# A change to a kernel

A Trainium2 kernel in raw Bass. Each change is traced through the code before it is run; then its result is given, and at the end why.

## The inputs

From the reference program:

~~~python
kernel_name = 'mk_macaron_d1_jaxref_r8_8a7b65'
~~~

The reference program's inputs, by name, type and shape:

~~~text
L0_attn_x: float32 [8, 512, 128]
L0_attn_miu_x: float32 [1, 1, 128]
L0_attn_lambda_: float32 [5, 1, 1, 128]
L0_attn_A_lora: float32 [128, 160]
L0_attn_B_lora: float32 [5, 32, 128]
L0_attn_td_miu: float32 [1, 1, 128]
L0_attn_td_A: float32 [128, 64]
L0_attn_td_B: float32 [64, 128]
L0_attn_u: float32 [2, 64]
L0_attn_Wr: float32 [128, 128]
L0_attn_Wk: float32 [128, 128]
L0_attn_Wv: float32 [128, 128]
L0_attn_Wg: float32 [128, 128]
L0_attn_Wo: float32 [128, 128]
L0_attn_gn_gamma: float32 [128]
L0_attn_gn_beta: float32 [128]
L0_ffn_ln1_w: float32 [128]
L0_ffn_ln1_b: float32 [128]
L0_ffn_w_qkv: float32 [128, 384]
L0_ffn_w_proj: float32 [128, 128]
L0_ffn_ln2_w: float32 [128]
L0_ffn_ln2_b: float32 [128]
L0_ffn_gate_w: float32 [128, 8]
L0_ffn_gate_b: float32 [8]
L0_ffn_w1: float32 [8, 128, 512]
L0_ffn_w2: float32 [8, 512, 128]
~~~

## The kernel

This version passes the check below. Parts that the changes do not touch are left out, as marked.

~~~python
from contextlib import ExitStack
import concourse.bass as bass
from concourse import mybir
F32 = mybir.dt.float32
BF16 = mybir.dt.bfloat16
I32 = mybir.dt.int32
ALU = mybir.AluOpType
ACT = mybir.ActivationFunctionType
AX_X = mybir.AxisListType.X
ds = bass.ds
P = 128
B, T = 8, 512
TOK = B * T
NT = TOK // P
TPB = T // P
# ... lines 16 to 26 stand in the diff
SLOTS = TOK // P + E
EPS = 1e-5
RING = 4
SL = 8
ST = NT // SL
SW = ST * P
def own(nc, name):
    return f"{name}_{nc.next_id()}"
class Phase(ExitStack):
# ... lines 36 to 38 left out
    def semaphore(self, name):
        self.semaphores.append(self.nc.alloc_semaphore(own(self.nc, name)))
# ... lines 41 to 46 left out
def wait_apart(eng, passed, *waits):
    for sem, value in waits:
        eng.wait_ge(sem, value)
    eng.sem_inc(passed, 1)
def pipeline(eng, count, stages, step, unroll=2):
    peeled = -(-(stages + stages % 2 + 2) // unroll) * unroll
    for j in range(peeled):
        step(j, j % unroll, lambda k, j=j: j >= k)
    with eng.Fori(peeled // unroll, count // unroll) as turn:
        for i in range(unroll):
            step(unroll * turn + i, i, lambda k: True)
    for j in range(count, count + stages):
        step(j, j % unroll, lambda k, j=j: j - k < count)
def after(eng, sem, j, back=0, per=1):
    if not isinstance(j, int) or j - back >= 0:
        eng.wait_ge(sem, (j - back + 1) * per)
def after_same_parity(eng, sem, j, i, back=0, per=16):
    if not isinstance(j, int) or j - back >= 0:
        eng.wait_ge(sem, (j - back - i) * (per // 2) + per)
class LayerNorm:
    def __init__(self, nc, ctx, name, tiles, eps, width=P, bufs=1):
        self.nc, self.tiles, self.eps, self.width, self.bufs = nc, tiles, eps, width, bufs
        def sb(what, shape, dt=F32):
            return ctx.enter_context(nc.sbuf_tensor(own(nc, f"{name}_{what}"), shape, dt))
# ... lines 71 to 75 left out
        def sem(what):
            return ctx.semaphore(f"{name}_{what}")
# ... lines 78 to 85 left out
    def center(self, vec, n, src, i=0):
        v = self.nc.vector
        v.tensor_reduce(self.total[:], src, AX_X, ALU.add).then_inc(self.mean_step, 1)
        vec.wait_ge(self.mean_step, 2 * n + 1)
        v.tensor_scalar(self.mean[:], self.total[:], 1.0 / self.width, None, ALU.mult).then_inc(self.mean_step, 1)
# ... lines 91 to 93 left out
        v.tensor_tensor(self.centered[i][:], src, self.wide(self.mean[:]), ALU.subtract).then_inc(self.is_centered, 1)
# ... lines 95 to 97 left out
    def variance(self, vec, n, i=0):
# ... lines 99 to 102 left out
        v.tensor_reduce(self.square_sum[:], self.square[:], AX_X, ALU.add).then_inc(self.sum_step, 1)
# ... lines 104 to 111 left out
    def scale(self, pool, n, dst, i=0, *waits):
        self.power_(pool, n, i)
        wait_apart(pool, self.passed, (self.pool_step, n + 1), *waits)
        self.nc.gpsimd.tensor_tensor(dst, self.centered[i][:], self.wide(self.rstd[:, i, :]), ALU.mult).then_inc(self.done, 1)
    def scale_on_vector(self, vec, n, dst, i=0):
        vec.wait_ge(self.pool_step, n + 1)
        self.nc.vector.tensor_tensor(dst, self.centered[i][:], self.wide(self.rstd[:, i, :]), ALU.mult).then_inc(self.done, 1)
    def wait_done(self, eng, n):
        eng.wait_ge(self.done, n + 2)
    def done_free(self, eng, n):
        eng.wait_ge(self.done, n + 1)
def slices_of(x_dram):
    return x_dram.rearrange("b t c -> (b t) c").rearrange("(n p) c -> p n c", p=P)
def tiles_of(dram):
    return dram.rearrange("(n p) c -> p n c", p=P)
def load_constants(nc, ctx, d, x_all, padding, xs):
    s = {}
    def sb(name, shape, dt=F32):
        s[name] = ctx.enter_context(nc.sbuf_tensor(own(nc, name), shape, dt))
        return s[name]
    def column(name):
        return d["L0_ffn_" + name].rearrange("(c a) -> c a", a=1)
    first = [(sb("ident", [P, P]), d["ident"]), (sb("w_qkv", [P, 3 * P]), d["w_qkv"]),
             (sb("ln1_w", [P, 1]), column("ln1_w")), (sb("ln1_b", [P, 1]), column("ln1_b"))]
    rest = [(sb("w_proj", [P, P]), d["L0_ffn_w_proj"]),
# ... lines 137 to 145 left out
    for name in ("WkT", "WvT", "WrT", "WgT", "WoT"):
        rest.append((sb(name, [P, P]), d[name]))
    rest += [(sb("A_lora", [P, 5 * LORA]), d[a + "A_lora"]), (sb("td_A", [P, HS]), d[a + "td_A"]),
# ... lines 149 to 151 left out
             (sb("u", [P, 1]), d[a + "u"].rearrange("h (n a) -> (h n) a", a=1)),
             (sb("gn_w", [P, 1]), d[a + "gn_gamma"].rearrange("(c a) -> c a", a=1)),
             (sb("gn_b", [P, 1]), d[a + "gn_beta"].rearrange("(c a) -> c a", a=1)),
             (sb("level_masks", [P, DIAG_LEVELS + 1, BLOCK], I32), d["level_masks"])]
# ... lines 156 to 162 stand in the diff
    cast = ctx.semaphore("ident_cast")
    zeros_set, zeroed = ctx.semaphore("zeros_set"), ctx.semaphore("zeroed")
    x_slices = slices_of(d["L0_attn_x"])
    def load_rest(sp):
        with sp.Fori(1, SL // 2) as pair:
            for i in range(2):
                sp.wait_ge(s["x_loaded"][i], 16 * pair)
                here = ds((2 * pair + i) * ST, ST)
                sp.dma_start(x_all[:, here, :], x_slices[:, here, :]).then_inc(s["x_loaded"][i], 16)
        for dst, src in rest:
            sp.dma_start(dst[:], src).then_inc(rest_loaded, 16)
        for f in range(4):
            at = slice(f * LORA, (f + 1) * LORA)
            sp.dma_start(s["B_lora"][at, f, :], d[a + "B_lora"][f]).then_inc(rest_loaded, 16)
# ... lines 177 to 179 left out
    def wait_rest(sp):
        sp.wait_ge(rest_loaded, 16 * (len(rest) + 4))
        sp.wait_ge(zeroed, 16 * 2 * (SLOTS // (NT // 4)))
    with nc.Block() as block:
        @block.sync
        def _(sp):
            for dst, src in first:
                sp.dma_start(dst[:], src).then_inc(loaded, 16)
            for i in range(2):
                here = slice(i * ST, (i + 1) * ST)
                sp.dma_start(x_all[:, here, :], x_slices[:, here, :]).then_inc(s["x_loaded"][i], 16)
            sp.wait_ge(loaded, 16 * len(first))
            sp.wait_ge(zeros_set, 3)
# ... lines 193 to 201 stand in the diff
            nc.gpsimd.memset(padding[:, 0:NT // 4, 0:P], 0.0).then_inc(zeros_set, 1)
            nc.gpsimd.memset(padding[:, 0:NT // 4, P:], float(TOK)).then_inc(zeros_set, 1)
    return s, load_rest, wait_rest
def qkv_phase(nc, ps, s, x_all, z_all, v_all, qd, kd, load=None):
    with Phase(nc) as ctx:
        def sb(name, shape, dt=F32):
            return ctx.enter_context(nc.sbuf_tensor(own(nc, name), shape, dt))
        sems = []
        def sem(name):
            x = ctx.semaphore(name)
            sems.append(x)
            return x
        def sbs(name, shape, dt=F32):
            return [sb(f"{name}{i}", shape, dt) for i in range(2)]
        def sem(name):
            return ctx.semaphore(name)
# ... lines 218 to 228 stand in the diff
        with nc.Block() as block:
            @block.sync
            def _(sp):
                def step(j, i, present):
                    o = 1 - i
                    if present(3):
# ... lines 235 to 241 stand in the diff
                for k in "qk":
                    for i in range(2):
                        sp.wait_ge(stored[k][i], 16 * SL // 2)
                if load is not None:
                    load[1](sp)
            @block.vector
            def _(vec):
                v = nc.vector
                def step(j, i, present):
                    o = 1 - i
                    if present(0):
                        if load is not None:
                            after_same_parity(vec, s["x_loaded"][i], j, i)
                        lna.center(vec, j, x_all[:, ds(j * ST, ST), :], i)
                    if present(1):
                        lna.wait_done(vec, j - 1)
                        lnb.center(vec, j - 1, z_all[:, ds((j - 1) * ST, ST), :], o)
# ... lines 259 to 267 stand in the diff
                        lnb.variance(vec, j - 1, o)
                pipeline(vec, SL, 3, step)
            @block.scalar
            def _(act):
                a = nc.scalar
                def step(j, i, present):
                    o = 1 - i
                    if present(3):
                        for k in "qk":
                            after(act, made[k], j, 3)
                            after_same_parity(act, stored[k][o], j - 3, o, 2)
                            a.activation(parts[k][o][:, 0, :], psX[k][o], ACT.Copy).then_inc(high[k], 1)
# ... lines 280 to 287 left out
                                     scale=s["ln1_w"][:, 0:1]).then_inc(h_ready, 1)
                    if present(3):
                        after(act, made["v"], j, 3)
                        if isinstance(j, int) and j == 3:
# ... lines 292 to 301 stand in the diff
                g = nc.gpsimd
                def step(j, i, present):
                    o = 1 - i
                    if present(0):
                        lna.scale(pool, j, z_all[:, ds(j * ST, ST), :], i)
# ... lines 307 to 321 stand in the diff
                def step(j, i, present):
                    o = 1 - i
# ... lines 324 to 330 stand in the diff
                        for q in range(ST):
                            last = t.matmul(psV[o][:, q * P:(q + 1) * P], hT[o][:, q * P:(q + 1) * P],
                                            s["w_qkv"][:, 2 * P:], start=True, stop=True)
                        last.then_inc(made["v"], 1)
                    if present(2):
                        lnb.wait_done(pe, j - 2)
                        for q in range(ST):
                            last = t.transpose(psT[i][:, q * P:(q + 1) * P], zn[i][:, q, :], s["ident"][:])
                        last.then_inc(turned, 1)
                pipeline(pe, SL, 3, step)
def attention_phase(nc, ps, s, v_all, y_all, qd, kd):
    with Phase(nc) as ctx:
        def sb(name, shape, dt=F32):
# ... lines 344 to 361 stand in the diff
        s_ready, s_read = sem("s_ready"), sem("s_read")
        e_ready, e_read = sem("e_ready"), sem("e_read")
        pv_unit = sem("pv_unit")
        split_step, split_done, rows_turned, rows_kept, rows_placed = (
# ... lines 366 to 385 stand in the diff
            with eng.Fori(1, B - 1) as b:
                for g in range(NG):
                    step(b, g, False, False)
            for g in range(NG):
                step(B - 1, g, False, True)
        with nc.Block() as block:
# ... lines 392 to 410 stand in the diff
                        sp.wait_ge(e_ready, GROUP * TPB * (NG * b + g - NG + 1))
                        load_group(b, g)
            @block.gpsimd
# ... lines 414 to 447 stand in the diff
                place(0, 0, 1)
                split_max(1, 1)
                def step(b, g, first, last):
                    if not (last and g == NG - 1):
                        place((g + 1) % NG, (g + 1) % 2, NG * b + g + 2)
                    if not first or g > 0:
                        bb, gg = (b, g - 1) if g else (b - 1, NG - 1)
                        if not last or g == 0:
                            pool.wait_ge(pv_unit, TPB * (NG * b + g))
                            stage(bb + 1, gg)
                    if not (last and g >= NG - 2):
                        split_max(g % 2, NG * b + g + 2)
                bodies(pool, step)
# ... lines 461 to 495 stand in the diff
                    g2, b2 = (g + 2) % NG, (b if g < 2 else b + 1)
                    for u in range(TPB):
                        if u == 0:
                            pe.wait_ge(rows_placed, PLACED * (G + 1))
# ... lines 500 to 581 stand in the diff
                        "p q (h d) -> p q h d", h=GROUP), o[:, :, :, 0:DK],
# ... lines 583 to 599 stand in the diff
    with Phase(nc) as ctx:
        def sb(name, shape, dt=F32):
            return ctx.enter_context(nc.sbuf_tensor(own(nc, name), shape, dt))
        def sem(name):
            return ctx.semaphore(name)
        def sbs(name, shape, dt=F32):
            return [sb(f"{name}{i}", shape, dt) for i in range(2)]
        ln = LayerNorm(nc, ctx, "ln2", ST, EPS, bufs=2)
        y_in, normed = sbs("y_in", [P, ST, P]), sbs("normed", [P, ST, P])
        yT, h2T, x1 = sbs("yT", [P, SW]), sbs("h2T", [P, SW]), sb("x1", [P, ST, P])
# ... lines 610 to 615 left out
        with nc.Block() as block:
            @block.sync
            def _(sp):
                def step(j, i, present):
                    o = 1 - i
                    if present(0):
                        after(sp, y_turned, j, 2)
                        sp.dma_start(y_in[i][:], y_all[:, ds(j * ST, ST), :]).then_inc(y_loaded[i], 16)
                    if present(2):
                        ln.wait_done(sp, j - 2)
                        sp.dma_start(y_all[:, ds((j - 2) * ST, ST), :], normed[i][:]).then_inc(norm_stored[i], 16)
                pipeline(sp, SL, 2, step)
                for i in range(2):
                    sp.wait_ge(norm_stored[i], 16 * SL // 2)
# ... lines 630 to 662 left out
            def _(act):
                a = nc.scalar
                def step(j, i, present):
                    o = 1 - i
                    if present(0):
                        after(act, y_turned, j)
                        after(act, projected, j, 2)
                        a.activation(yT[i][:], psY[i], ACT.Copy).then_inc(y_kept, 1)
# ... lines 671 to 679 left out
            def _(vec):
# ... lines 681 to 701 left out
                vec.wait_ge(logits_kept, SL)
                vec.wait_ge(halved, SL)
# ... lines 704 to 712 left out
def route_phase(nc, ps, s, rows, logits, slot, expert, xs):
    with Phase(nc) as ctx:
        def sb(name, shape, dt=F32):
            return ctx.enter_context(nc.sbuf_tensor(own(nc, name), shape, dt))
        def sem(name):
            return ctx.semaphore(name)
        best, first = sb("best", [P, NT]), sb("first", [P, NT])
# ... lines 720 to 724 left out
        step, one_hot_ready, ranked, slots_ready, scattered, numbered = (
            sem("step"), sem("one_hot_ready"), sem("ranked"), sem("slots_ready"), sem("scattered"), sem("numbered"))
        rank = ps[:, 0, 0:NT * E]
        count = ps[:, 0, NT * E:2 * NT * E]
        c = s["counts"]
        with nc.Block() as block:
            @block.vector
            def _(vec):
                v = nc.vector
                v.tensor_copy(rows[:, :, P:], s["token"][:].unsqueeze(2)).then_inc(numbered, 1)
# ... lines 735 to 748 left out
                v.tensor_copy(slot_f[:], first[:]).then_inc(one_hot_ready, 1)
# ... lines 750 to 775 left out
            def _(pe):
# ... lines 777 to 780 left out
                t.matmul(count, s["ones"][:], hot, start=True, stop=True).then_inc(ranked, 1)
            @block.gpsimd
            def _(pool):
                pool.wait_ge(slots_ready, 1)
                pool.wait_ge(numbered, 1)
                for i in range(NT):
                    pool.indirect_dma_start(xs, bass.IndirectOffsetOnAxis(ap=slot[:, i:i + 1], axis=0),
                                            rows[:, i, :], None).then_inc(scattered, 16)
                pool.wait_ge(scattered, 16 * NT)
def expert_phase(nc, ps, s, expert, xs, ys):
    with Phase(nc) as ctx:
        def sb(name, shape, dt=F32):
            return [ctx.enter_context(nc.sbuf_tensor(own(nc, f"{name}{i}"), shape, dt)) for i in range(2)]
        def sem(name):
            return ctx.semaphore(name)
# ... lines 796 to 800 left out
        x_loaded = [sem(f"x_loaded{i}") for i in range(RING)]
# ... lines 802 to 805 left out
        psX, psH, psT, psY = ([ps[:, 2 * k + i, :] for i in range(2)] for k in range(4))
        with nc.Block() as block:
# ... lines 808 to 884 left out
            def _(pool):
                def step(j, slot, present):
                    out_slot = (slot - 3) % RING
                    if present(2):
                        tile, at = j - 2, (slot - 2) % RING
# ... lines 890 to 901 left out
def combine_phase(nc, x_all, y_all, ys, out):
    with Phase(nc) as ctx:
        y_loaded = [ctx.semaphore(f"y_loaded{j}") for j in range(SL)]
        added, stored = ctx.semaphore("added"), ctx.semaphore("stored")
# ... lines 906 to 929 left out
class Signal:
    def __init__(self, nc, ctx, name, per=1):
        self.sem, self.per = ctx.semaphore(name), per
    def wait(self, eng, b, k=None):
        eng.wait_ge(self.sem, self.per * b + (self.per if k is None else k) + 1)
    def at(self, b, k=None):
# ... lines 936 to 940 left out
LORA = 32
NH, HS = 2, 64
BLOCK = 32
# ... lines 944 to 946 left out
def turn_phase(nc, ps, s, x_all, y_all, ys, zT):
    with Phase(nc) as ctx:
# ... lines 949 to 951 left out
        added, turned, kept, zero = (ctx.semaphore(n) for n in ("added", "r_turned", "r_kept", "r_zero"))
# ... lines 953 to 997 left out
                            last = nc.tensor.transpose(ps[:, i, q * P:(q + 1) * P], normed[i][:, q, :], s["ident"][:])
                        last.then_inc(turned, 1)
                pipeline(pe, SL, 0, step)
def recurrence_phase(nc, ps, s, x_all, zT):
    with Phase(nc) as ctx:
        def sb(name, shape, dt=F32):
            return ctx.enter_context(nc.sbuf_tensor(own(nc, "r_" + name), shape, dt))
        def two(name, shape, dt=F32):
# ... lines 1006 to 1079 left out
        with nc.Block() as block:
            @block.vector
            def _(vec):
                v = nc.vector
                def next_xm(b, i):
                    x = zT[:, ds(b, 1), 1:].rearrange("p a t -> p (a t)")
                    before = zT[:, ds(b, 1), 0:T].rearrange("p a t -> p (a t)")
# ... lines 1087 to 1151 left out
                def scan_state(b, i):
                    kv_made.wait(vec, b)
                    for c in range(1, TPB):
                        for h in range(NH):
                            at = slice(h * HS, (h + 1) * HS)
# ... lines 1157 to 1230 left out
            def _(act):
# ... lines 1232 to 1241 left out
                def mix_rate(b, i):
                    w_made.wait(act, b)
                    decay_ready.free(act, b)
                    a.activation(rate[:], ps[:, W_BANK, :], ACT.Exp, bias=s["td_miu"][:, 0:1]).then_inc(rate_ready.sem, 1)
# ... lines 1246 to 1249 left out
                    a.activation(decay[i][:], rate[:], ACT.Exp, scale=-1.0).then_inc(decay_ready.sem, 1)
                def mix_k(b, i):
# ... lines 1252 to 1257 left out
                    a.activation(k0[i][:], ps[:, K_BANK, :], ACT.Copy).then_inc(k_kept.sem, 1)
                def mix_v(b, i):
                    v_made.wait(act, b)
                    a.activation(v_rows[i][:].rearrange("p c w -> p (c w)"), ps[:, V_BANK, :], ACT.Copy).then_inc(v_kept.sem, 1)
                def mix_r(b, i):
                    r_made.wait(act, b)
                    a.activation(q0[i][:], ps[:, R_BANK, :], ACT.Copy).then_inc(r_kept.sem, 1)
# ... lines 1265 to 1268 left out
                def mix_chain(b, i):
                    for l in range(LEVELS):
# ... lines 1271 to 1279 left out
                        a.activation(k_factor[l][:, :, 0], pairs[:, :, 1], ACT.Copy).then_inc(factors.sem, 1)
                def scan_keys(b, i):
                    kT_made.wait(act, b)
                    kv_made.free(act, b)
                    a.activation(kT[:].rearrange("p c w -> p (c w)"), ps[:, KT_BANK, :], ACT.Copy).then_inc(kT_kept.sem, 1)
# ... lines 1285 to 1288 left out
                    for at, to in ((slice(0, 32), slice(32, 64)), (slice(64, 96), slice(96, 128)), (slice(0, 64), slice(64, 128))):
                        a.activation(aT[at, :, :, to], far[at, :, :, to], ACT.Copy).then_inc(far_kept.sem, 1)
                    level_kept.wait(act, b)
                    for q in range(P // BLOCK):
                        at = slice(q * BLOCK, (q + 1) * BLOCK)
                        a.activation(aT[at, :, :, at], diag[at, :, :, :], ACT.Copy).then_inc(near_kept.sem, 1)
# ... lines 1295 to 1299 left out
            def _(pe):
                t = nc.tensor
                def project(b, bank, weights, f, made, rows=P):
                    mixed_ready.wait(pe, b, f + 1)
                    t.matmul(ps[0:rows, bank, :], weights, mixed[f][:], start=True, stop=True).then_inc(made.sem, 1)
# ... lines 1305 to 1349 left out
                def level(b, i, l):
# ... lines 1351 to 1360 left out
                    for c in range(TPB):
                        for block_ in range(P // BLOCK):
                            for h in range(NH):
                                at = slice(h * HS, (h + 1) * HS)
# ... lines 1365 to 1372 left out
                def scan_far(b, i):
                    bank = LEVEL_BANK
                    for half in (BLOCK, 2 * BLOCK):
                        l = 5 if half == BLOCK else 6
                        wait_apart(pe, passed["pe"], q_next.at(b, l), k_next.at(b, l), level_kept.at(b))
                        q, k = qx[l % 2], kx[l % 2]
                        for c in range(TPB):
                            for first in range(0, P, 2 * half):
                                for h in range(NH):
                                    at = slice(h * HS, (h + 1) * HS)
# ... lines 1383 to 1413 left out
                def tail_turn(b, i):
                    gn.wait_done(pe, b)
                    for c in range(TPB):
                        last = t.transpose(ps[:, YT_BANK, c * P:(c + 1) * P], yn[:, c, :], s["ident"][:])
# ... lines 1418 to 1433 left out
ORDER = (("scan", "start"), ("mix", "lora"), ("tail", "norm"), ("scan", "level1"), ("mix", "shift0"),
         ("mix", "mixed0"), ("scan", "level2"), ("mix", "shift1"), ("tail", "turn"), ("mix", "mixed1"),
# ... lines 1436 to 1439 left out
def program(nc, d, out):
    with Phase(nc) as ctx:
        def sb(name, shape, dt=F32):
            return ctx.enter_context(nc.sbuf_tensor(own(nc, name), shape, dt))
        ps = ctx.enter_context(nc.psum_tensor("ps", [P, 8, 512], F32))
# ... lines 1445 to 1452 stand in the diff
        logits, slot, expert = sb("logits", [P, NT, E]), sb("slot", [P, NT], I32), sb("expert", [P, SLOTS], I32)
        def ffn(copy, load=None):
            with ExitStack() as inner:
                v_all = inner.enter_context(nc.sbuf_tensor(own(nc, "v_all"), [P, NT, H, DK + 1], F32))
                qkv_phase(nc, ps, s, x_all, z_all, v_all, qd, kd, load)
                attention_phase(nc, ps, s, v_all, y_all, qd, kd)
            project_phase(nc, ps, s, x_all, z_all, y_all, logits)
            route_phase(nc, ps, s, rows, logits, slot, expert, xs[copy])
            expert_phase(nc, ps, s, expert, xs[copy], ys)
        ffn(0, load)
        with ExitStack() as inner:
            zT = inner.enter_context(nc.sbuf_tensor("zT", [P, B, T + 1], F32))
# ... lines 1465 to 1471 left out
def kernel(**inputs):
# ... lines 1473 to 1478 left out
    def give(name, a):
        a = _np.ascontiguousarray(a)
        arrays[f"in_{name}"] = a
        d[name] = nc.dram_tensor(f"in_{name}", a.shape, _mybir.dt.from_np(a.dtype), kind="ExternalInput").ap()
# ... lines 1483 to 1506 left out
~~~

## The check

Each version is built for the chip and then run in the instruction-level simulator with its race detector on. The run must end, and the outputs must be finite and agree with the reference within bounds. A version can fail by a data race, a semaphore race, a deadlock, NaN or inf, wrong values, a read of memory that it has not written, or a refusal by the build. The simulator fills memory that was never written with NaN and refuses most reads of bytes that still belong to an earlier tile. The race detector takes semaphore waits and drains, with what follows from them, as order. Queue order serves between TensorE's matmuls and transposes, except in the row-tile case below; on another engine it does not order a compute instruction's write after an earlier compute instruction's read, whatever the distance. It also counts as data races, when nothing orders them, two engines on one PSUM bank and 32-partition quadrant, reads included; two matmuls from different row tiles of one tiling mode into one bank and quadrant; and two Pool instructions in which different Q7 cores both read or both write the same 16 partitions, the cores being counted from each operand's start partition. A wait on an engine's compute instruction covers its earlier compute instructions. Most reads of SBUF or PSUM bytes last written under another tensor's name are refused, padding included.

## Change 1, to the kernel above

~~~diff
--- before.py
+++ after.py
@@ -16,11 +16,13 @@
 H, DK = 16, 8
 GROUP = 4
 NG = H // GROUP
-SPLITS = 3
+F32R = mybir.dt.float32r
+SPLITS = 2
 ROWS = SPLITS * SPLITS * DK
-MAXROW = 96
+ZEROROW = ROWS
+MAXROW = ZEROROW + 1
 STACK = MAXROW + SPLITS
-TWO_ONES = 1.0 + 0x3F80 * 2.0 ** -23
+HALF = 64
 VW = 32
 E, HID = 8, 512
 HC = HID // P
@@ -156,7 +158,6 @@
     sb("B_lora", [P, 4, P])
     sb("gn_w_half", [P, 1])
     sb("gn_b_half", [P, 1])
-    sb("ident16", [P, P], BF16)
     sb("ones", [P, P])
     loaded, rest_loaded = ctx.semaphore("constants_loaded"), ctx.semaphore("rest_loaded")
     s["x_loaded"] = [ctx.semaphore("x_loaded0"), ctx.semaphore("x_loaded1")]
@@ -193,9 +194,8 @@
         @block.vector
         def _(vec):
             vec.wait_ge(loaded, 16 * len(first))
-            nc.vector.tensor_copy(s["ident16"][:], s["ident"][:]).then_inc(cast, 1)
             nc.vector.memset(s["ones"][:], 1.0).then_inc(cast, 1)
-            vec.wait_ge(cast, 2)
+            vec.wait_ge(cast, 1)
         @block.gpsimd
         def _(pool):
             nc.gpsimd.memset(s["B_lora"][:], 0.0).then_inc(zeros_set, 1)
@@ -218,11 +218,10 @@
         lna = LayerNorm(nc, ctx, "lna", ST, EPS, bufs=2)
         lnb = LayerNorm(nc, ctx, "lnb", ST, EPS, bufs=2)
         zn, hT = sbs("zn", [P, ST, P]), sbs("hT", [P, SW])
-        parts = {k: sbs(k + "_parts", [P, SPLITS, SW], BF16) for k in "qk"}
-        rest = {k: sbs(k + "_rest", [P, SW]) for k in "qk"}
+        parts = {k: sbs(k + "_parts", [P, SPLITS, SW], F32R) for k in "qk"}
         ones_set, turned, h_ready = sem("ones_set"), sem("turned"), sem("h_ready")
         made = {k: sem(k + "_made") for k in "qkv"}
-        high, mid, low, diff = ({k: sem(k + w) for k in "qk"} for w in ("_high", "_mid", "_low", "_diff"))
+        high, low = ({k: sem(k + w) for k in "qk"} for w in ("_high", "_low"))
         v_kept, stored = sem("v_kept"), {k: [sem(k + "_stored0"), sem(k + "_stored1")] for k in "qk"}
         psT, psV = [ps[:, i, :] for i in range(2)], [ps[:, 6 + i, :] for i in range(2)]
         psX = {"q": [ps[:, 2 + i, :] for i in range(2)], "k": [ps[:, 4 + i, :] for i in range(2)]}
@@ -235,7 +234,7 @@
                         for k, dram in (("q", qd), ("k", kd)):
                             after(sp, low[k], j, 3)
                             sp.dma_start(dram.rearrange("(c i) h t -> (i h) c t", i=DK)[:, :, ds((j - 3) * SW, SW)],
-                                         parts[k][o][:]).then_inc(stored[k][o], 16)
+                                         parts[k][o][:].bitcast(F32)).then_inc(stored[k][o], 16)
                 if load is not None:
                     load[0](sp)
                 pipeline(sp, SL, 3, step)
@@ -259,9 +258,8 @@
                     if present(3):
                         for k in "qk":
                             after(vec, high[k], j, 3)
-                            after(vec, low[k], j, 5)
-                            v.tensor_tensor(rest[k][o][:], psX[k][o], parts[k][o][:, 0, :],
-                                            ALU.subtract).then_inc(diff[k], 1)
+                            v.tensor_tensor(parts[k][o][:, 1, :], psX[k][o], parts[k][o][:, 0, :].bitcast(F32),
+                                            ALU.subtract).then_inc(low[k], 1)
                     if present(0):
                         lna.variance(vec, j, i)
                     if present(1):
@@ -292,10 +290,6 @@
                             act.wait_ge(ones_set, 1)
                         a.activation(v_all[:, ds((j - 3) * ST, ST), :, 0:DK],
                                      psV[o].rearrange("p (t h d) -> p t h d", h=H, d=DK), ACT.Copy).then_inc(v_kept, 1)
-                    if present(3):
-                        for k in "qk":
-                            after(act, diff[k], j, 3)
-                            a.activation(parts[k][o][:, 1, :], rest[k][o][:], ACT.Copy).then_inc(mid[k], 1)
                 pipeline(act, SL, 3, step)
             @block.gpsimd
             def _(pool):
@@ -307,15 +301,10 @@
                     if present(1):
                         free = [] if isinstance(j, int) and j < 3 else [(turned, j - 2)]
                         lnb.scale(pool, j - 1, zn[o][:], o, *free)
-                    if present(3):
-                        for k in "qk":
-                            after(pool, mid[k], j, 3)
-                            g.tensor_tensor(parts[k][o][:, 2, :], rest[k][o][:], parts[k][o][:, 1, :],
-                                            ALU.subtract).then_inc(low[k], 1)
                 lna.start(pool)
                 lnb.start(pool)
                 g.memset(v_all[:, :, :, DK:], 1.0).then_inc(ones_set, 1)
-                pipeline(pool, SL, 3, step)
+                pipeline(pool, SL, 1, step)
             @block.tensor
             def _(pe):
                 t = nc.tensor
@@ -324,7 +313,7 @@
                     if present(3):
                         after(pe, h_ready, j, 3)
                         for m, k in enumerate("qk"):
-                            after(pe, diff[k], j, 5)
+                            after(pe, low[k], j, 5)
                             t.matmul(psX[k][o], s["w_qkv"][:, m * P:(m + 1) * P], hT[o][:],
                                      start=True, stop=True).then_inc(made[k], 1)
                         after(pe, v_kept, j, 5)
@@ -344,18 +333,19 @@
             return ctx.enter_context(nc.sbuf_tensor(own(nc, name), shape, dt))
         def sem(name):
             return ctx.semaphore(name)
-        qs = [sb(f"q_stack{i}", [P, GROUP, T], BF16) for i in range(NG)]
-        ks = [sb(f"k_stack{i}", [P, GROUP, T], BF16) for i in range(NG)]
+        PAIRS = GROUP // 2
+        qs = [sb(f"q_stack{i}", [P, PAIRS, T], F32R) for i in range(NG)]
+        ks = [sb(f"k_stack{i}", [P, PAIRS, T], F32R) for i in range(NG)]
         vs = [sb(f"v_stack{i}", [P, TPB, GROUP, VW]) for i in range(NG)]
         probs = [sb(f"probs{i}", [P, GROUP, T]) for i in range(2)]
-        maxima = [sb(f"maxima{i}", [P, GROUP, TPB]) for i in range(2)]
-        neg_rest = sb("neg_rest", [P, GROUP * TPB])
-        neg_parts = sb("neg_parts", [P, SPLITS, GROUP * TPB], BF16)
-        max_rows = [sb(f"max_rows{i}", [SPLITS * GROUP * TPB, P], BF16) for i in range(2)]
+        maxima = [sb(f"maxima{i}", [P, 2, PAIRS, TPB]) for i in range(2)]
+        NMAX = 2 * SPLITS * PAIRS * TPB
+        neg_wide = sb("neg_wide", [P, P], F32R)
+        neg_parts = neg_wide[:, 0:NMAX].rearrange("p (e a m) -> p e a m", e=2, a=SPLITS)
+        max_rows = [sb(f"max_rows{i}", [P, P], F32R) for i in range(2)]
         oT = sb("oT", [P, T])
         inv = sb("inv", [P, TPB, GROUP])
-        k_zeroed, k_set = [sem("k_zeroed0"), sem("k_zeroed1")], [sem("k_set0"), sem("k_set1")]
-        q_set, v_set = sem("q_set"), sem("v_set")
+        k_set, q_set, v_set = sem("k_set"), sem("q_set"), sem("v_set")
         loaded = [sem(f"stack_loaded{i}") for i in range(NG)]
         pool_passed, pe_passed = sem("pool_passed"), sem("pe_passed")
         v_staged = sem("v_staged")
@@ -366,20 +356,26 @@
             sem("split_step"), sem("split_done"), sem("rows_turned"), sem("rows_kept"), sem("rows_placed"))
         o_kept, o_turned, inv_ready, o_done = sem("o_kept"), sem("o_turned"), sem("inv_ready"), sem("o_done")
         psS = ps[:, 0:4, :]
-        psE = ps[:, 4:6, :]
-        psO = [ps[:, 6, :], ps[:, 7, :]]
-        NMAX = GROUP * TPB
-        PER_LOAD = 16 * (2 * SPLITS + SPLITS - 1)
-        PLACED = 16
-        def in_pairs(stack):
-            return stack.rearrange("p h t -> p (h t)").bitcast(F32)
-        def set_keys(eng, engine, half):
-            stacks = ks[2 * half:2 * half + 2]
-            for stack in stacks:
-                engine.memset(in_pairs(stack[:]), 0.0).then_inc(k_zeroed[half], 1)
-            eng.wait_ge(k_zeroed[half], 2)
-            for stack in stacks:
-                engine.memset(in_pairs(stack[MAXROW:STACK, :, :]), TWO_ONES).then_inc(k_set[half], 1)
+        RINGS, FIRST_RING = 3, 4
+        psO = ps[:, 7, :]
+        PER_LOAD = 16 * 12
+        PLACED = 16 * 2
+        E_ORDER = (1, 0, 3, 2)
+        RING = []
+        for u in range(TPB):
+            RING += [("e", u, 0), ("e", u, 1)]
+            if u == 1:
+                RING.append(("o",))
+            if u == 2:
+                RING.append(("m",))
+            RING += [("e", u, 2), ("e", u, 3)]
+        assert len(RING) % RINGS == 0
+        def ring(*user):
+            return ps[:, FIRST_RING + RING.index(user) % RINGS, :]
+        def half(h):
+            return slice(HALF * (h % 2), HALF * (h % 2) + STACK)
+        def score_rows(h):
+            return slice(HALF * (h % 2), HALF * (h % 2) + MAXROW)
         def bodies(eng, step):
             for g in range(NG):
                 step(0, g, True, False)
@@ -392,19 +388,18 @@
             @block.sync
             def _(sp):
                 def load_group(b, g):
-                    heads = slice(g * GROUP, (g + 1) * GROUP)
-                    for a in range(SPLITS):
-                        row = a * SPLITS * DK
-                        for st, dram, turn in ((qs, qd, 0), (ks, kd, a)):
-                            first = (SPLITS - turn) * DK
-                            sp.dma_start(st[g][row:row + first, :, :],
-                                         dram[turn * DK:, heads, ds(b * T, T)]).then_inc(loaded[g], 16)
-                            if turn:
-                                sp.dma_start(st[g][row + first:row + SPLITS * DK, :, :],
-                                             dram[0:turn * DK, heads, ds(b * T, T)]).then_inc(loaded[g], 16)
+                    def rows(dram, first, count, e):
+                        heads = dram.rearrange("c (n p e) t -> c n p e t", p=PAIRS, e=2)
+                        return heads[first:first + count, g, :, e, ds(b * T, T)]
+                    for e in range(2):
+                        for a in range(SPLITS):
+                            row = HALF * e + a * SPLITS * DK
+                            sp.dma_start(qs[g][row:row + SPLITS * DK, :, :].bitcast(F32),
+                                         rows(qd, 0, SPLITS * DK, e)).then_inc(loaded[g], 16)
+                            for at in (row, row + DK):
+                                sp.dma_start(ks[g][at:at + DK, :, :].bitcast(F32),
+                                             rows(kd, a * DK, DK, e)).then_inc(loaded[g], 16)
                 for g in range(NG):
-                    sp.wait_ge(q_set, g + 1)
-                    sp.wait_ge(k_set[g // 2], g % 2 + 1)
                     load_group(0, g)
                 with sp.Fori(1, B) as b:
                     for g in range(NG):
@@ -414,34 +409,30 @@
             def _(pool):
                 g_ = nc.gpsimd
                 for i in range(NG):
-                    g_.memset(in_pairs(qs[i][:]), 0.0).then_inc(q_set, 1)
+                    for e in range(2):
+                        g_.memset(qs[i][HALF * e + ZEROROW:HALF * e + MAXROW, :, :].bitcast(F32), 0.0).then_inc(q_set, 1)
+                pool.wait_ge(q_set, 2 * NG)
                 for i in range(NG):
-                    last = g_.memset(vs[i][:], 0.0)
-                last.then_inc(v_set, 1)
-                set_keys(pool, g_, 1)
-                pool.wait_ge(k_set[1], 2)
+                    g_.memset(vs[i][:], 0.0).then_inc(v_set, 1)
+                g_.memset(neg_wide[:, NMAX:].bitcast(F32), 0.0).then_inc(v_set, 1)
                 def stage(b, g):
                     g_.tensor_copy(vs[g][:, :, :, 0:DK + 1],
                                    v_all[:, ds(b * TPB, TPB), g * GROUP:(g + 1) * GROUP, :]).then_inc(v_staged, 1)
                 def place(g, i, count):
                     wait_apart(pool, pool_passed, (rows_kept, count))
-                    pool.dma_start(qs[g][MAXROW:STACK, :, :],
-                                   max_rows[i][:]).then_inc(rows_placed, 16)
+                    for e in range(2):
+                        at, rows = HALF * e + MAXROW, SPLITS * PAIRS * TPB
+                        pool.dma_start(qs[g][at:at + SPLITS, :, :].bitcast(F32),
+                                       max_rows[i][e * rows:(e + 1) * rows, :].bitcast(F32)).then_inc(rows_placed, 16)
                 def split_max(i, group):
-                    m = maxima[i][:].rearrange("p h q -> p (h q)")
+                    m = maxima[i][:].rearrange("p e h q -> p e (h q)")
                     turned = [] if isinstance(group, int) and group == 0 else [(rows_turned, group)]
                     wait_apart(pool, pool_passed, (s_read, 8 * group + 8), *turned)
-                    g_.tensor_scalar(neg_rest[:], m, -1.0, None, ALU.mult).then_inc(split_step, 1)
-                    wait_apart(pool, pool_passed, (split_step, 4 * group + 1))
-                    g_.tensor_copy(neg_parts[:, 0, :], neg_rest[:]).then_inc(split_step, 1)
-                    wait_apart(pool, pool_passed, (split_step, 4 * group + 2))
-                    g_.tensor_tensor(neg_rest[:], neg_rest[:], neg_parts[:, 0, :], ALU.subtract).then_inc(split_step, 1)
-                    wait_apart(pool, pool_passed, (split_step, 4 * group + 3))
-                    g_.tensor_copy(neg_parts[:, 1, :], neg_rest[:]).then_inc(split_step, 1)
-                    wait_apart(pool, pool_passed, (split_step, 4 * group + 4))
-                    g_.tensor_tensor(neg_parts[:, 2, :], neg_rest[:], neg_parts[:, 1, :],
+                    g_.tensor_copy(neg_parts[:, :, 0, :], m).then_inc(split_step, 1)
+                    wait_apart(pool, pool_passed, (split_step, group + 1))
+                    g_.tensor_tensor(neg_parts[:, :, 1, :], m, neg_parts[:, :, 0, :].bitcast(F32),
                                      ALU.subtract).then_inc(split_done, 1)
-                pool.wait_ge(v_set, 1)
+                pool.wait_ge(v_set, NG + 1)
                 for g in range(NG):
                     stage(0, g)
                 split_max(0, 0)
@@ -461,35 +452,59 @@
             @block.tensor
             def _(pe):
                 t = nc.tensor
-                def s_pair(g, u, pair, count):
-                    if not (isinstance(count, int) and count < 2):
+                def score(g, u, h, count):
+                    if h % 2 == 0 and not (isinstance(count, int) and count < 2):
                         pe.wait_ge(s_read, count - 1)
-                    for h in (2 * pair, 2 * pair + 1):
-                        last = t.matmul(psS[:, h, :], qs[g][0:MAXROW, h, u * P:(u + 1) * P], ks[g][0:MAXROW, h, :],
-                                        start=True, stop=True)
-                    last.then_inc(s_ready, 1)
-                def e_head(g, u, h, count):
-                    if not (isinstance(count, int) and count < 2):
-                        pe.wait_ge(e_read, count - 1)
-                    t.matmul(psE[:, h % 2, :], ks[g][0:STACK, h, u * P:(u + 1) * P], qs[g][0:STACK, h, :],
+                    mm = t.matmul(psS[:, h, :], qs[g][score_rows(h), h // 2, u * P:(u + 1) * P],
+                                  ks[g][score_rows(h), h // 2, :], start=True, stop=True)
+                    if h % 2:
+                        mm.then_inc(s_ready, 1)
+                def ring_free(b, g, first, last, *user):
+                    G = NG * b + g
+                    at = RING.index(user) - RINGS
+                    if at < 0 and first and g == 0:
+                        return
+                    if at >= 0 and RING[at] == ("o",) and first and g == 0:
+                        at -= RINGS
+                    if at >= 0 and RING[at] == ("m",) and last and g == NG - 1:
+                        at -= RINGS
+                    group = G if at >= 0 else G - 1
+                    before = RING[at]
+                    if before[0] == "e":
+                        pe.wait_ge(e_read, GROUP * TPB * group + GROUP * before[1] + before[2] + 1)
+                    elif before[0] == "o":
+                        pe.wait_ge(o_done, group)
+                    else:
+                        pe.wait_ge(rows_kept, group + 2)
+                def exponent(b, g, first, last, u, n):
+                    h = E_ORDER[n]
+                    ring_free(b, g, first, last, "e", u, n)
+                    t.matmul(ring("e", u, n), ks[g][half(h), h // 2, u * P:(u + 1) * P], qs[g][half(h), h // 2, :],
                              start=True, stop=True).then_inc(e_ready, 1)
                 def pv(g, u, unit):
                     pe.wait_ge(e_read, 4 * unit + 4)
                     for h in range(GROUP):
-                        last = t.matmul(psO[g % 2][VW * h:VW * (h + 1), :], vs[g][:, u, h, :], probs[u % 2][:, h, :],
+                        last = t.matmul(psO[VW * h:VW * (h + 1), :], vs[g][:, u, h, :], probs[u % 2][:, h, :],
                                         start=(u == 0), stop=(u == TPB - 1))
                     last.then_inc(pv_unit, 1)
-                def turn_max(g, count, *bank_free):
-                    wait_apart(pe, pe_passed, (split_done, count), *bank_free)
-                    t.transpose(psO[g % 2][0:SPLITS * NMAX, 0:P // 2].bitcast(BF16),
-                                neg_parts[:].rearrange("p c m -> p (c m)"), s["ident16"][:]).then_inc(rows_turned, 1)
+                def turn_max(count):
+                    pe.wait_ge(split_done, count)
+                    t.transpose(ring("m")[:, 0:P], neg_wide[:].bitcast(F32), s["ident"][:]).then_inc(rows_turned, 1)
+                def turn_o(count):
+                    pe.wait_ge(o_kept, count)
+                    for q in range(TPB):
+                        last = t.transpose(ring("o")[:, q * P:(q + 1) * P], oT[:, q * P:(q + 1) * P], s["ident"][:])
+                    last.then_inc(o_turned, 1)
+                pe.wait_ge(k_set, 2 * NG)
+                pe.wait_ge(q_set, 2 * NG)
+                pe.wait_ge(v_set, NG + 1)
                 for i in range(2):
                     pe.wait_ge(loaded[i], PER_LOAD)
                     for u in range(TPB):
-                        for pair in range(2):
-                            s_pair(i, u, pair, 8 * i + 2 * u + pair)
+                        for h in range(GROUP):
+                            score(i, u, h, 8 * i + 2 * u + h // 2)
                     if i == 0:
-                        turn_max(0, 1)
+                        turn_max(1)
                 def step(b, g, first, last):
                     G = NG * b + g
                     ahead = not (last and g >= NG - 2)
@@ -500,82 +515,81 @@
                             if ahead:
                                 pe.wait_ge(loaded[g2], PER_LOAD * (b2 + 1))
                         unit = TPB * G + u
-                        e_head(g, u, 0, 4 * unit)
-                        e_head(g, u, 1, 4 * unit + 1)
+                        def ahead_score(h):
+                            if ahead:
+                                score(g2, u, h, 8 * (G + 2) + 2 * u + h // 2)
+                        ahead_score(0)
+                        exponent(b, g, first, last, u, 0)
+                        ahead_score(1)
+                        exponent(b, g, first, last, u, 1)
+                        if u == 1 and not (first and g == 0):
+                            ring_free(b, g, first, last, "o")
+                            turn_o(G)
+                        if u == 2 and not (last and g == NG - 1):
+                            ring_free(b, g, first, last, "m")
+                            turn_max(G + 2)
+                        ahead_score(2)
+                        exponent(b, g, first, last, u, 2)
+                        ahead_score(3)
                         if u > 0:
                             if u == 1:
                                 pe.wait_ge(v_staged, G + 1)
-                                if not (first and g < 2):
-                                    pe.wait_ge(rows_kept, G + 1)
-                                    pe.wait_ge(o_done, G - 1)
-                                else:
-                                    pe.wait_ge(rows_kept, G + 1)
+                                if not (first and g == 0):
+                                    pe.wait_ge(o_kept, G)
                             pv(g, u - 1, unit - 1)
-                            if u == 2 and not (last and g == NG - 1):
-                                turn_max((g + 1) % NG, G + 2, *([] if first and g == 0 else [(o_done, G)]))
                         elif not (first and g == 0):
                             pv((g - 1) % NG, TPB - 1, unit - 1)
-                        e_head(g, u, 2, 4 * unit + 2)
-                        e_head(g, u, 3, 4 * unit + 3)
-                        if u == 1 and not (first and g == 0):
-                            turn_o((g - 1) % NG, G)
-                        if ahead:
-                            for pair in range(2):
-                                s_pair(g2, u, pair, 8 * (G + 2) + 2 * u + pair)
-                def turn_o(g, count):
-                    pe.wait_ge(o_kept, count)
-                    for q in range(TPB):
-                        last = t.transpose(psO[g % 2][:, q * P:(q + 1) * P], oT[:, q * P:(q + 1) * P], s["ident"][:])
-                    last.then_inc(o_turned, 1)
+                        exponent(b, g, first, last, u, 3)
                 bodies(pe, step)
                 pv(NG - 1, TPB - 1, TPB * NG * B - 1)
-                turn_o(NG - 1, NG * B)
+                turn_o(NG * B)
             @block.scalar
             def _(act):
                 a = nc.scalar
-                def keep_rows(g, i, count):
+                def keep_rows(i, count):
                     act.wait_ge(rows_turned, count)
                     if not (isinstance(count, int) and count < 3):
                         act.wait_ge(rows_placed, PLACED * (count - 2))
-                    a.activation(max_rows[i][:], psO[g % 2][0:SPLITS * NMAX, 0:P // 2].bitcast(BF16),
-                                 ACT.Copy).then_inc(rows_kept, 1)
-                def keep_o(g, count):
+                    a.activation(max_rows[i][0:NMAX, :], ring("m")[0:NMAX, 0:P], ACT.Copy).then_inc(rows_kept, 1)
+                def keep_o(count):
                     act.wait_ge(pv_unit, TPB * count)
                     if not (isinstance(count, int) and count < 2):
                         act.wait_ge(o_turned, count - 1)
-                    a.activation(oT[:], psO[g % 2], ACT.Copy).then_inc(o_kept, 1)
-                keep_rows(0, 0, 1)
+                    a.activation(oT[:], psO, ACT.Copy).then_inc(o_kept, 1)
+                keep_rows(0, 1)
                 def step(b, g, first, last):
                     G = NG * b + g
                     for u in range(TPB):
                         unit = TPB * G + u
-                        for h in range(GROUP):
-                            act.wait_ge(e_ready, 4 * unit + h + 1)
-                            if h == 0 and not (first and g == 0 and u < 2):
+                        for n, h in enumerate(E_ORDER):
+                            if u == 0 and n == 3 and not (first and g == 0):
+                                keep_o(G)
+                            if u == 2 and n == 2 and not (last and g == NG - 1):
+                                keep_rows((g + 1) % 2, G + 2)
+                            act.wait_ge(e_ready, 4 * unit + n + 1)
+                            if n == 0 and not (first and g == 0 and u < 2):
                                 act.wait_ge(pv_unit, unit - 1)
-                            a.activation(probs[u % 2][:, h, :], psE[:, h % 2, :], ACT.Exp,
+                            a.activation(probs[u % 2][:, h, :], ring("e", u, n), ACT.Exp,
                                          scale=float(DK) ** -0.5).then_inc(e_read, 1)
-                            if u == 2 and h == 1 and not (last and g == NG - 1):
-                                keep_rows((g + 1) % NG, (g + 1) % 2, G + 2)
-                            if u == 0 and h == 3 and not (first and g == 0):
-                                keep_o((g - 1) % NG, G)
                 bodies(act, step)
-                keep_o(NG - 1, NG * B)
+                keep_o(NG * B)
             @block.vector
             def _(vec):
                 v = nc.vector
-                set_keys(vec, v, 0)
+                for i in range(NG):
+                    for e in range(2):
+                        v.memset(ks[i][HALF * e + ZEROROW:HALF * e + STACK, :, :].bitcast(F32), 1.0).then_inc(k_set, 1)
                 def reduce_pair(i, u, pair, group):
                     vec.wait_ge(s_ready, 8 * group + 2 * u + pair + 1)
                     if u == 0 and pair == 0 and not (isinstance(group, int) and group < 2):
                         vec.wait_ge(split_done, group - 1)
-                    v.tensor_reduce(maxima[i][:, 2 * pair:2 * pair + 2, u:u + 1], psS[:, 2 * pair:2 * pair + 2, :], AX_X,
-                                    ALU.max).then_inc(s_read, 1)
+                    v.tensor_reduce(maxima[i][:, :, pair, u:u + 1], psS[:, 2 * pair:2 * pair + 2, :], AX_X,
+                                    ALU.max, negate=True).then_inc(s_read, 1)
                 def normalize(b, g, count):
                     vec.wait_ge(o_turned, count)
                     if not (isinstance(count, int) and count == 1):
                         vec.wait_ge(o_done, count - 1)
-                    o = psO[g % 2].rearrange("p (q h w) -> p q h w", q=TPB, h=GROUP)
+                    o = ring("o").rearrange("p (q h w) -> p q h w", q=TPB, h=GROUP)
                     v.reciprocal(inv[:], o[:, :, :, DK]).then_inc(inv_ready, 1)
                     vec.wait_ge(inv_ready, count)
                     v.tensor_tensor(y_all[:, ds(b * TPB, TPB), g * GROUP * DK:(g + 1) * GROUP * DK].rearrange(
@@ -583,17 +597,19 @@
                         inv[:].unsqueeze(3).broadcast_to([P, TPB, GROUP, DK]), ALU.mult).then_inc(o_done, 1)
                 for i in range(2):
                     for u in range(TPB):
-                        for pair in range(2):
+                        for pair in range(PAIRS):
                             reduce_pair(i, u, pair, i)
                 def step(b, g, first, last):
                     G = NG * b + g
+                    ahead = not (last and g >= NG - 2)
                     for u in range(TPB):
+                        if ahead:
+                            reduce_pair(g % 2, u, 0, G + 2)
                         if u == 1 and not (first and g == 0):
                             bb, gg = (b, g - 1) if g else (b - 1, NG - 1)
                             normalize(bb, gg, G)
-                        if not (last and g >= NG - 2):
-                            for pair in range(2):
-                                reduce_pair(g % 2, u, pair, G + 2)
+                        if ahead:
+                            reduce_pair(g % 2, u, 1, G + 2)
                 bodies(vec, step)
                 normalize(B - 1, NG - 1, NG * B)
 def project_phase(nc, ps, s, x_all, z_all, y_all, logits):
@@ -1445,8 +1461,8 @@
         x_all, z_all = sb("x_all", [P, NT, P]), sb("z_all", [P, NT, P])
         rows = sb("rows", [P, NT, P + 1])
         y_all = rows[:, :, 0:P]
-        qd = nc.dram_tensor("q_split", (SPLITS * DK, H, TOK), BF16, kind="Internal").ap()
-        kd = nc.dram_tensor("k_split", (SPLITS * DK, H, TOK), BF16, kind="Internal").ap()
+        qd = nc.dram_tensor("q_split", (SPLITS * DK, H, TOK), F32, kind="Internal").ap()
+        kd = nc.dram_tensor("k_split", (SPLITS * DK, H, TOK), F32, kind="Internal").ap()
         xs = [nc.dram_tensor(f"sorted{i}", (SLOTS * P, P + 1), F32, kind="Internal").ap() for i in range(2)]
         ys = nc.dram_tensor("expert_out", (TOK, P), F32, kind="Internal").ap()
         s, *load = load_constants(nc, ctx, d, x_all, rows, xs)
~~~

### Trace

1. The diff, hunk by hunk.
 - Constants: SPLITS 3 to 2, so ROWS=32, ZEROROW=32, MAXROW=33, STACK=35; HALF=64.
 - Constants loading: `ident16` goes, and `cast` is waited at 1.
 - qkv: `parts` become F32R, `rest`, `mid` and `diff` go, and `low` moves to Vector; Pool runs `pipeline(pool, SL, 1, step)`.
 - Attention: stacks hold two heads per slot, at partitions 0 and 64. `neg_wide`, `max_rows` and the maxima layout are new.
 - PSUM: scores in banks 0-3, a ring in 4-6, psO in 7.
 - Loads, placements, the max split, and PE/ACT/Vector order all change. `negate=True` is added.
 - DRAM q and k become F32, 16 rows.

2. qkv parts. ACT writes part 0 after `after_same_parity(act, stored[k][o], j - 3, o, 2)`. Vector then waits `high[k]` and writes part 1. Could part 1 overwrite an unfinished store? The ACT wait precedes `high`, and the store covers both parts, so no. PE rewrites psX[o] after `after(pe, low[k], j, 5)`: at j=5 it waits low>=1, after both readers of tile 0. ACT and Vector read the bank in turn through `high`.

3. Waits lost with the Vector's `low` wait and Pool's third stage. The old `low` came from Pool and also covered Pool's earlier lnb.scale. Does lnb.center(j-1) now overwrite centered[o] still read by lnb.scale(j-3)? Vector first executes `lna.wait_done(vec, j - 1)`. Pool's lna.scale(j-1) follows lnb.scale(j-3), issued in Pool step j-2, and a wait covers earlier Pool instructions. The order survives. With one stage, peeled=4, the loop handles 4..7 and the tail is j=8 with only present(1): lnb.scale(7). All eight tiles are produced.

4. Stack contents. For half e, q rows at 64e are [qh,ql,qh,ql] and k rows [kh,kh,kl,kl], giving all four products over 32 rows. Row 32 is q=0, k=1. Rows 33-34 are the two negative-max parts against ones. Scores use 33 rows and exponents 35, so no unset row is read: Pool memsets q row 32/96, Vector k rows 32-34/96-98, `place` the rest. PE waits `k_set` 8, `q_set` 8, `v_set` 5. SP's loads touch rows 0-31 and 64-95 only, so dropping its set waits leaves no overlap. Three DMAs for each of four (e,a) gives 12, equal to PER_LOAD/16.

5. Head order. DRAM `(n p e)` gives head 4g+2p+e; matmuls use h//2 and h%2, bank h. Maxima [:, :, pair, u] put e first. A transposed row is 16e+8a+4pair+q; `place` takes 16 rows of 128 into [2,2,512], in the order a, pair, t. The element counts are both 2048 and the orders agree. The reduce gives -max, replacing the multiply by -1.

6. Operands. F32R matmuls have both sides F32R, K 33 or 35 at partition 0 or 64, N=512 in one bank. Memsets start at 32 and 96. The transpose is F32 throughout by bitcast, 128x128, with `neg_wide[:, NMAX:]` zeroed first, so no NaN enters it. DMAs are bitcast F32 to F32, avoiding the cast the Trainium skill's DMA page limits to GpSimd for an F32R destination. ACT writes max_rows rows 0-31, exactly those the two DMAs read.

7. Pool cores. A one-partition memset at 32 uses core 0, while a full `vs` memset has core 2 there. `pool.wait_ge(q_set, 2 * NG)` separates them. Later compute operands start at partition 0. In split_max the second instruction waits split_step=group+1, and the first waits rows_turned=group before overwriting neg_parts.

8. Ring. Its 18 entries are e0 0-3, e1 4-5, o 6, e1 7-8, e2 9-10, m 11, e2 12-13, e3 14-17. So o is bank 4 and m bank 6.
 - Group 0, entry 2 (bank 6) returns without a wait although turn_max(1) used it. Is keep_rows still reading? At u=0 PE waits rows_placed 32, whose DMAs follow rows_kept 1. It is finished.
 - Group 0, entry 9: o is skipped, at becomes 3, the wait is e_read 4.
 - Group 1: entry 0 waits on entry 15 of group 0, e_read 16*0+12+1+1=14. Entry 9 waits o_done 1, produced by normalising group 0.
 - Entry 14 in group G waits rows_kept G+2, matching keep_rows. In group 31 m is absent, and entry 8 is used instead.

9. Row tiles. Odd and even heads use different 64-row tiles. Score bank h always has the same tile. Ring banks mix tiles, but every reuse waits for ACT or Vector's completed read of the earlier output, so two tiles cannot write one bank unordered. psO gets full-height matmuls in four separate quadrants.

10. psO and probs. In group G>0, PE at u=0 runs pv for the last old unit before exponent n=3. ACT, before that n=3, runs keep_o(G), waiting pv_unit 4G, which is then available. PE's new pv at u=1 waits o_kept G. ACT's first probs write waits pv_unit>=unit-1, meaning unit-2 is finished. The buffers have two slots, so this fits.

11. Deadlock trial.
 - Start: scores 0, turn_max(1), ACT keeps, Pool places, scores 1, split_max(1,1) at s_read 16.
 - Group 0, u=2: turn_max(2) needs split_done 2, already reachable; ACT keep_rows sits before e(2,2), as on PE.
 - Middle G=5: turn_o(5) follows e(1,1), Vector normalises after reduce pair 0, whose scores h=0,1 PE has already issued. PE then waits o_done 5 at entry 9. Score h=2 of u=1 waits s_read for u=0 pair 1, earlier on Vector. No cycle appears.
 - turn_max(7) needs split of group 6, done in Pool step 4 after s_read 56.
 - Last group: no scores or m, pv, keep_o(32), turn_o(32), normalize(32) match.

12. Placement and load reuse. keep_rows(G+2) waits rows_placed 32G before rewriting its slot. place(G+1) cannot start before PE had seen 32G, so mixed increments do not satisfy it early. SP reloads stack g after all 16 exponents of its old group; each load's total is reached before the next begins.

13. Space: q and k stacks keep 4 KiB each; the rest grows by under 1 KiB in attention, and qkv shrinks. Two parts replace three, with F32R rounding; the residual is kept, so precision should hold.

14. The riskiest access is ring reuse across 64-row tiles; `ring_free`'s `pe.wait_ge(e_read, ...)` closes it, with rows_placed at the start. What remains is an unseen F32R builder rule or precision. The forecast is a pass.

Verdict before the run: it passes the check (chance of passing: 80 in 100).

### Result

The version passed the check. It also gave the right result on a Trainium2 chip.

## Why change 1 passed

A near version failed with a data race:

~~~text
RaceCondition: Serialization hazard (Pool instruction with Q7 core 0 writing SBUF partitions 32-47 then Pool instruction with Q7 core 2 writing SBUF partitions 32-47): the earlier instruction is Pool instruction #50 and engine Pool is only synchronized with Pool instructions through #43 when the current instruction issues; two Q7 cores both reading, or both writing, the same 16 SBUF partitions at the same time can corrupt data and hang the Pool engine (seen on trn2 hardware). Make the Pool engine wait for the earlier instruction's completion before it issues the current one.
Earlier instruction:
[cut]
~~~

From that version to this one (the hunks that bear on the fault; 4 others are left out):

~~~diff
--- before.py
+++ after.py
@@ -412,4 +412,5 @@
                     for e in range(2):
                         g_.memset(qs[i][HALF * e + ZEROROW:HALF * e + MAXROW, :, :].bitcast(F32), 0.0).then_inc(q_set, 1)
+                pool.wait_ge(q_set, 2 * NG)
                 for i in range(NG):
                     g_.memset(vs[i][:], 0.0).then_inc(v_set, 1)
@@ -459,5 +460,5 @@
                     if h % 2:
                         mm.then_inc(s_ready, 1)
-                def ring_free(b, g, first, *user):
+                def ring_free(b, g, first, last, *user):
                     G = NG * b + g
                     at = RING.index(user) - RINGS
~~~

The place where it could most easily have broken is the Pool start of the attention phase. The new stacks put the zero row at partitions 32 and 96, so `g_.memset(qs[i][HALF * e + ZEROROW:HALF * e + MAXROW, :, :]...)` starts there. Counted from the operand's start, core 0 does that write. The following `g_.memset(vs[i][:], 0.0)` starts at 0, so core 2 covers partitions 32-47.

The near version lacked `pool.wait_ge(q_set, 2 * NG)` between them. Its message names core 0 then core 2, both writing SBUF partitions 32-47, with #50 unfinished and Pool synchronized only through #43. The pair is cut off; it is likely one of the eight `qs` memsets, then a `vs` memset. The added wait asks for all eight increments.

The deciding rule comes from the check and the message: two Q7 cores must not both write the same 16 partitions without a completion wait or an explicit drain between. The Trainium skill's GPSIMD page agrees that consecutive Pool instructions are no barrier between cores.

Reuse of the ring banks holds by `ring_free`, with PE's `rows_placed` wait covering the first exponent in bank 6. In group 31 no `m` transpose is issued, so entry 14 steps back to entry 8. Without that step it would wait for `rows_kept` 33 while ACT gives 32; that hang was not run.

The trace in hindsight. Step 7 decided it: it names core 0 against core 2 at partition 32 and quotes the wait that separates them. It leaves out the same overlap at partition 96, where core 6 does the `vs` write and the same wait serves.

Step 8 recounts correctly, including the fallback to entry 8 in group 31. Step 14 ranks ring reuse as riskiest, while the near version failed at the wait of step 7.

Step 13's precision claim, "precision should hold", was a guess, and step 14 left an unseen F32R builder rule open. The simulator pass settles both for the check, and the correct chip result supports the precision there.

To carry over. When a Pool write moves to a nonzero start partition, count its Q7 cores from that start and look for a completion wait or a drain before the next Pool write covering those partitions from another start. When the last trip skips a ring user, recount the wait that its successor would make.
